# A change to a kernel

A Trainium2 kernel in Tile for eight cores. Each change is traced through the code before it is run; then its result is given, and at the end why.

## The inputs

From the reference program:

~~~python
kernel_name = 'mk_metaformer_d2_conv_nchw256_r4_5c0ffc'
~~~

The reference program's inputs, by name, type and shape, before any split over the cores:

~~~text
x: bfloat16 [4, 64, 56, 56]
L0_conv_conv1_w: bfloat16 [16, 64]
L0_conv_bn_gamma: bfloat16 [16]
L0_conv_bn_beta: bfloat16 [16]
L0_conv_bn_mean: bfloat16 [16]
L0_conv_bn_var: bfloat16 [16]
L0_conv_conv2_w: bfloat16 [196, 16]
L0_conv_conv2_b: bfloat16 [196]
L0_ffn_gate_w: bfloat16 [64, 16]
L0_ffn_gate_b: bfloat16 [16]
L0_ffn_w1: bfloat16 [16, 64, 128]
L0_ffn_w2: bfloat16 [16, 64, 128]
L0_ffn_w3: bfloat16 [16, 128, 64]
L1_conv_S1s: bfloat16 [48, 64, 3, 3]
L1_conv_S2s: bfloat16 [6, 72, 64]
L1_conv_U1s: bfloat16 [6, 8, 64]
L1_conv_U2s: bfloat16 [432, 64, 3, 3]
L1_conv_bias: bfloat16 [64]
L1_ffn_U_i: bfloat16 [64, 64]
L1_ffn_V_i: bfloat16 [64, 64]
L1_ffn_b_i: bfloat16 [64]
L1_ffn_U_f: bfloat16 [64, 64]
L1_ffn_V_f: bfloat16 [64, 64]
L1_ffn_b_f: bfloat16 [64]
L1_ffn_U_c: bfloat16 [64, 64]
L1_ffn_V_c: bfloat16 [64, 64]
L1_ffn_b_c: bfloat16 [64]
L1_ffn_U_o: bfloat16 [64, 64]
L1_ffn_V_o: bfloat16 [64, 64]
L1_ffn_b_o: bfloat16 [64]
~~~

## The kernel

This version passes the check below.

~~~python
import numpy as np
from concourse import bass, mybir
from concourse.masks import make_identity
BF = mybir.dt.bfloat16
F32 = mybir.dt.float32
H16 = mybir.dt.float16
F32R = mybir.dt.float32r
AF = mybir.ActivationFunctionType
OP = mybir.AluOpType
AX = mybir.AxisListType
W = 49
L = 7
NCH = 56
FR = 17
IR = 23
CR = 15
RC = [(0, 9), (9, 8)]
def input_shard_spec():
    return {"x": (("core_a", "core_b"), None, None, None)}
class _Ctx:
    pass
def _layernorm(k, src, parts):
    nc, ps, sb = k.nc, k.ps, k.sb
    for lo, n, dst, eps in parts:
        xc = ps.tile([128, 512], F32, tag="ps", name="xc")
        nc.tensor.matmul(xc[:, :n], lhsT=k.cen[:], rhs=src(lo, n), start=True, stop=True)
        sq = sb.tile([128, 512], F32R, tag="sq", name="sq")
        nc.scalar.activation(sq[:, :n], xc[:, :n], AF.Square)
        var = ps.tile([128, 512], F32, tag="ps", name="var")
        nc.tensor.matmul(var[:, :n], lhsT=k.avg32[:], rhs=sq[:, :n], start=True, stop=True)
        ve = sb.tile([128, 512], F32, tag="ve", name="ve")
        nc.scalar.activation(ve[:, :n], var[:, :n], AF.Identity, bias=eps[:])
        rstd = sb.tile([128, 512], F32, tag="rstd", name="rstd")
        nc.gpsimd.tensor_tensor(rstd[:, :n], ve[:, :n], k.mh[:].to_broadcast([128, n]), OP.pow)
        a, b = xc[:, :n], rstd[:, :n]
        if len(dst.shape) == 3:
            a = a.rearrange("p (r c) -> p r c", c=56)
            b = b.rearrange("p (r c) -> p r c", c=56)
        nc.vector.tensor_tensor(dst, a, b, OP.mult)
def _plan(units, dve0=0.0, act0=0.0, pool0=0.0):
    d, a, p = dve0, act0, pool0
    res = []
    for n, can2x, act_pre in units:
        a += act_pre
        opts = [(d + (120 + n) / 0.96, "D")]
        ea = a + 60 + n / 1.1
        if can2x:
            opts.append((max(d, ea) + (58 + n / 2) / 0.96, "V"))
        opts.append((max(p, ea) + 2.04 * n, "P"))
        t, w = min(opts)
        if w == "D":
            d = t
        else:
            a = ea
            if w == "V":
                d += (58 + n / 2) / 0.96
            else:
                p = t
        res.append(w)
    return res
def kernel(tc, ins, outs):
    nc = tc.nc
    out = outs[0]
    k = _Ctx()
    k.nc = nc
    with (
        tc.sbuf_pool(name="const", bufs=1) as cp,
        tc.sbuf_pool(name="work", bufs=3) as sb,
    ):
        k.sb = sb
        pid = nc.sync.partition_id()
        half = nc.sync.snap(pid % 2)
        x3b = cp.tile([128, CR * 56], F32, name="x3")
        tn = cp.tile([128, CR * 56], H16, name="tn")
        x3 = x3b
        mask = cp.tile([128, 2], F32, name="mask")
        UU = cp.tile([128, 3, 128], BF, name="UU")
        VV = cp.tile([128, 3, 128], BF, name="VV")
        BB = cp.tile([3, 128], BF, name="BB")
        sel = cp.tile([3, 3 * NCH], BF, name="sel")
        with tc.psum_pool(name="ps", bufs=6) as ps, tc.psum_pool(name="acc", bufs=2) as pacc:
            k.ps = ps
            _front(tc, k, ins, cp, sb, ps, pacc, half, mask, UU, VV, BB, sel, x3, tn)
        _recurrence(tc, k, out, cp, sb, mask, UU, VV, BB, sel, x3, tn)
def _front(tc, k, ins, cp, sb, ps, pacc, half, mask, UU, VV, BB, sel, x3, tn):
    nc = k.nc
    xin = cp.tile([128, IR, 56], BF, name="xin")
    x = ins["x"]
    nc.sync.dma_start(out=xin[0:64, 5:23, :], in_=x[0, :, bass.ds(half * 28, 18), :])
    nc.sync.dma_start(out=xin[64:128, 0:19, :], in_=x[0, :, bass.ds(half * 28 + 9, 19), :])
    nc.sync.dma_start(out=xin[0:64, 0:5, :], in_=x[0, :, bass.ds(half * 23, 5), :])
    nc.sync.dma_start(out=xin[64:128, 19:23, :], in_=x[0, :, bass.ds(half * 24 + 28, 4), :])
    w2n = cp.tile([98, 2, 16], BF, name="w2n")
    nc.scalar.dma_start(out=w2n[:], in_=ins["L0_conv_conv2_w"][:, :].rearrange("(t r) j -> r t j", t=2))
    c1n = cp.tile([16, 128], BF, name="c1n")
    for g in range(2):
        nc.scalar.dma_start(out=c1n[:, g * 64:g * 64 + 64], in_=ins["L0_conv_conv1_w"][:, :])
    b2n = cp.tile([98, 2], BF, name="b2n")
    with nc.allow_non_contiguous_dma(reason="small weights"):
        nc.scalar.dma_start(out=b2n[:], in_=ins["L0_conv_conv2_b"][:].rearrange("(t r) -> r t", t=2))
    bn = cp.tile([16, 4], BF, name="bn")
    for i, nm in enumerate(("gamma", "beta", "mean", "var")):
        nc.gpsimd.dma_start(out=bn[:, i:i + 1], in_=ins["L0_conv_bn_" + nm][:].rearrange("(p o) -> p o", o=1))
    mk = np.ones((2, 128, 2), np.float32)
    mk[0, :64, 0] = 0.0
    mk[1, 64:, 1] = 0.0
    masktab = nc.inline_tensor(mk.reshape(2, 256), name="masktab")
    nc.sync.dma_start(out=mask[:], in_=masktab[bass.ds(half, 1), :].rearrange("o (p t) -> (o p) t", t=2))
    ident = cp.tile([128, 128], BF, name="ident")
    make_identity(nc, ident[:])
    avg = cp.tile([128, 128], BF, name="avg")
    nc.vector.memset(avg[:], 0.0)
    nc.vector.memset(avg[0:64, 0:64], 1.0 / 64)
    nc.vector.memset(avg[64:128, 64:128], 1.0 / 64)
    k.cen = cp.tile([128, 128], BF, name="cen")
    nc.vector.tensor_tensor(k.cen[:], ident[:], avg[:], OP.subtract)
    k.avg32 = cp.tile([128, 128], F32R, name="avg32")
    nc.vector.tensor_copy(k.avg32[:], avg[:])
    k.mh = cp.tile([128, 1], F32, name="mh")
    nc.vector.memset(k.mh[:], -0.5)
    eps6 = cp.tile([128, 1], F32, name="eps6")
    nc.vector.memset(eps6[:], 1e-6)
    eps5 = cp.tile([128, 1], F32, name="eps5")
    nc.vector.memset(eps5[:], 1e-5)
    warm = cp.tile([128, 1], F32, name="warm")
    nc.scalar.activation(warm[:], eps5[:], AF.Silu)
    xn = cp.tile([128, IR, 62], H16, name="xn")
    nc.vector.memset(xn[:, :, 0:3], 0.0)
    nc.vector.memset(xn[:, :, 59:62], 0.0)
    idh = cp.tile([128, 128], H16, name="idh")
    nc.vector.tensor_copy(idh[:], ident[:])
    s17 = cp.tile([32, 128], F32, name="s17")
    nc.vector.memset(s17[:], 0.0)
    for q in range(4):
        nc.vector.tensor_copy(s17[:, q * 32:q * 32 + 16], ident[0:32, 0:16])
    for c in (48, 112):
        nc.vector.tensor_copy(s17[:, c:c + 1], ident[0:32, 16:17])
    w1lhs = cp.tile([128, 128], BF, name="w1lhs")
    nc.vector.memset(w1lhs[:], 0.0)
    tp = ps.tile([128, 512], F32, tag="ps", name="tp")
    nc.tensor.matmul(tp[:, 0:16], lhsT=c1n[:], rhs=ident[0:16, 0:16], start=True, stop=True)
    for g in range(2):
        pp = slice(64 * g, 64 * g + 64)
        for q in (g, g + 2):
            nc.vector.tensor_copy(w1lhs[pp, q * 32:q * 32 + 16], tp[pp, 0:16])
    w2r = cp.tile([98, 2, 2, 128], BF, name="w2r")
    nc.gpsimd.memset(w2r[:], 0.0)
    for h in range(2):
        for q in (h, h + 2):
            nc.gpsimd.tensor_copy(w2r[:, :, h, q * 32:q * 32 + 16], w2n[:])
        for c in (48, 112):
            nc.gpsimd.tensor_copy(w2r[:, :, h, c:c + 1], b2n[:].unsqueeze(2))
    w2t = cp.tile([128, 2, 196], BF, name="w2t")
    for h in range(2):
        tp = ps.tile([128, 512], F32, tag="ps", name="tp")
        for t in range(2):
            nc.tensor.matmul(tp[:, t * 98:(t + 1) * 98], lhsT=w2r[:, t, h, :], rhs=ident[0:98, 0:98], start=True, stop=True)
        nc.scalar.activation(w2t[:, h, :], tp[:, 0:196], AF.Copy)
    w2full = cp.tile([128, 49, 128], BF, name="w2full")
    w2v = w2t[:].rearrange("p h (g t) -> p t (h g)", g=4)
    for eng, t0, t1 in ((nc.vector, 0, 8), (nc.scalar, 8, 24), (nc.gpsimd, 24, 37), (nc.vector, 37, 49)):
        o = w2full[:, t0:t1, :].rearrange("p t (q c) -> p t q c", c=16)
        i = w2v[:, t0:t1, :].unsqueeze(3).to_broadcast([128, t1 - t0, 8, 16])
        if eng is nc.scalar:
            eng.activation(o, i, AF.Copy)
        else:
            eng.tensor_copy(o, i)
    bnp = cp.tile([32, 2], F32, name="bnp")
    nc.vector.memset(bnp[:, 0:1], 0.0)
    nc.vector.memset(bnp[:, 1:2], 1.0)
    bnf = cp.tile([16, 4], F32, name="bnf")
    nc.vector.tensor_copy(bnf[:], bn[:])
    nc.vector.tensor_scalar(bnp[0:16, 0:1], bnf[:, 3:4], 1e-5, None, OP.add)
    nc.gpsimd.tensor_tensor(bnp[0:16, 0:1], bnp[0:16, 0:1], k.mh[0:16], OP.pow)
    nc.vector.tensor_tensor(bnp[0:16, 0:1], bnp[0:16, 0:1], bnf[:, 0:1], OP.mult)
    nc.vector.tensor_tensor(bnp[0:16, 1:2], bnp[0:16, 0:1], bnf[:, 2:3], OP.mult)
    nc.vector.tensor_tensor(bnp[0:16, 1:2], bnf[:, 1:2], bnp[0:16, 1:2], OP.subtract)
    tp = ps.tile([128, 512], F32, tag="ps", name="tp")
    nc.tensor.matmul(tp[:, 0:2], lhsT=s17[:], rhs=bnp[:], start=True, stop=True)
    bns = cp.tile([128, 2], F32, name="bns")
    nc.vector.tensor_copy(bns[:], tp[:, 0:2])
    chunks = [(0, 8), (8, 8), (16, 7)]
    _layernorm(
        k, lambda lo, n: xin[:, lo // 56:(lo + n) // 56, :].rearrange("p r c -> p (r c)"),
        [(a * 56, n * 56, xn[:, a:a + n, 3:59], eps6) for a, n in chunks],
    )
    nc.vector.tensor_scalar(xn[:, 0:5, :], xn[:, 0:5, :], mask[:, 0:1], None, OP.mult)
    nc.vector.tensor_scalar(xn[:, 19:23, :], xn[:, 19:23, :], mask[:, 1:2], None, OP.mult)
    rr = cp.tile([128, FR, 56], H16, name="rr")
    accs = [pacc.tile([128, 512], F32, tag="acc", name=f"acc{i}") for i in range(2)]
    for r0, nr in RC:
        p1 = ps.tile([128, 512], F32, tag="ps", name="p1")
        nc.tensor.matmul(p1[:, :nr * 56], lhsT=w1lhs[:], rhs=xn[:, r0 + 3:r0 + 3 + nr, 3:59], start=True, stop=True)
        nc.scalar.activation(
            rr[:, r0:r0 + nr, :].rearrange("p r c -> p (r c)"), p1[:, :nr * 56], AF.Relu,
            bias=bns[:, 1:2], scale=bns[:, 0:1],
        )
    gw = cp.tile([128, 32], BF, name="gw")
    nc.gpsimd.memset(gw[:], 0.0)
    W1 = cp.tile([128, 16, 128], BF, name="W1")
    W2 = cp.tile([128, 16, 128], BF, name="W2")
    for p0 in (0, 64):
        nc.sync.dma_start(out=gw[p0:p0 + 64, p0 // 4:p0 // 4 + 16], in_=ins["L0_ffn_gate_w"][:, :])
        nc.sync.dma_start(out=W1[p0:p0 + 64], in_=ins["L0_ffn_w1"][:, :, :].rearrange("e d h -> d e h"))
        nc.sync.dma_start(out=W2[p0:p0 + 64], in_=ins["L0_ffn_w2"][:, :, :].rearrange("e d h -> d e h"))
    W3 = cp.tile([128, 16, 64], BF, name="W3")
    nc.sync.dma_start(out=W3[:], in_=ins["L0_ffn_w3"][:, :, :].rearrange("e h o -> h e o"))
    gb = cp.tile([119, 16], BF, name="gb")
    nc.sync.dma_start(out=gb[:], in_=ins["L0_ffn_gate_b"][:].rearrange("(o e) -> o e", o=1).to_broadcast([119, 16]))
    u2 = cp.tile([108, 4, 576], BF, name="u2")
    nc.sync.dma_start(out=u2[:], in_=ins["L1_conv_U2s"][:, :, :, :].rearrange("(q r) c a b -> r q (c a b)", q=4))
    s1 = cp.tile([48, 576], BF, name="s1")
    nc.sync.dma_start(out=s1[:], in_=ins["L1_conv_S1s"][:, :, :, :].rearrange("r c a b -> r (c a b)"))
    s2 = cp.tile([108, 4, 64], BF, name="s2")
    nc.sync.dma_start(out=s2[:], in_=ins["L1_conv_S2s"][:, :, :].rearrange("t r o -> (t r) o").rearrange("(q r) o -> r q o", q=4))
    u1 = cp.tile([48, 64], BF, name="u1")
    nc.sync.dma_start(out=u1[:], in_=ins["L1_conv_U1s"][:, :, :].rearrange("t r o -> (t r) o"))
    cbias = cp.tile([128, 1], BF, name="cbias")
    for p0 in (0, 64):
        nc.sync.dma_start(out=cbias[p0:p0 + 64, :], in_=ins["L1_conv_bias"][:].rearrange("(p o) -> p o", o=1))
    cbf = cp.tile([128, 1], F32, name="cbf")
    wc = cp.tile([128, 9, 128], BF, name="wc")
    selb = np.zeros((3, 3, NCH), np.float32)
    for i, sc in enumerate((0.5, 1.0, 0.5)):
        selb[i, i, :] = sc
    seltab = nc.inline_tensor(selb.reshape(3, 3 * NCH).copy(), name="seltab")
    self32 = cp.tile([3, 3 * NCH], F32, name="self32")
    cn = cp.tile([128, FR, 58], H16, name="cn")
    nc.gpsimd.memset(UU[:], 0.0)
    nc.gpsimd.memset(VV[:], 0.0)
    for i, g in enumerate("ico"):
        for p0 in (0, 64):
            nc.sync.dma_start(out=UU[p0:p0 + 64, i, p0:p0 + 64], in_=ins["L1_ffn_U_" + g][:, :])
            nc.sync.dma_start(out=VV[p0:p0 + 64, i, p0:p0 + 64], in_=ins["L1_ffn_V_" + g][:, :])
            nc.sync.dma_start(out=BB[i:i + 1, p0:p0 + 64], in_=ins["L1_ffn_b_" + g][:].rearrange("(o n) -> o n", o=1))
    nc.sync.dma_start(out=self32[:], in_=seltab[:, :])
    units = []
    for tap in range(49):
        for ci, (r0, nr) in enumerate(RC):
            units.append((nr * 56, (tap % 7) % 2 == 0, 0.0))
    plan = _plan(units)
    for tap in range(49):
        ky, kx = divmod(tap, 7)
        wps = []
        for ci, (r0, nr) in enumerate(RC):
            n = nr * 56
            pp = slice(64 * ci, 64 * ci + 64)
            wp = ps.tile([128, 512], F32, tag="ps", name="wp")
            nc.tensor.matmul(wp[:, :n], lhsT=w2full[pp, tap, :], rhs=rr[pp, r0:r0 + nr, :].rearrange("p r c -> p (r c)"), start=True, stop=True)
            wps.append(wp)
        for ci, (r0, nr) in enumerate(RC):
            n = nr * 56
            path = plan[tap * 2 + ci]
            wp = wps[ci]
            pr = sb.tile([128, 512], H16, tag="pr", name="pr", bufs=8)
            xs = xn[:, r0 + ky:r0 + ky + nr, kx:kx + 56]
            p3 = pr[:, :n].rearrange("p (r c) -> p r c", c=56)
            if path == "D":
                nc.vector.tensor_tensor(p3, wp[:, :n].rearrange("p (r c) -> p r c", c=56), xs, OP.mult)
            else:
                we = sb.tile([128, 512], H16, tag="we", name="we", bufs=6)
                nc.scalar.activation(we[:, :n], wp[:, :n], AF.Copy)
                eng = nc.vector if path == "V" else nc.gpsimd
                eng.tensor_tensor(p3, we[:, :n].rearrange("p (r c) -> p r c", c=56), xs, OP.mult)
            nc.tensor.matmul(accs[ci][:, :n], lhsT=idh[:], rhs=pr[:, :n], start=(tap == 0), stop=(tap == 48))
    x1 = cp.tile([128, FR * 56], F32, name="x1")
    x1b = cp.tile([128, FR * 56], H16, name="x1b")
    for (r0, nr), acc in zip(RC, accs):
        lo, n = r0 * 56, nr * 56
        xs = xin[:, r0 + 3:r0 + 3 + nr, :].rearrange("p r c -> p (r c)")
        nc.vector.tensor_tensor(x1[:, lo:lo + n], acc[:, :n], xs, OP.add)
        nc.scalar.activation(x1b[:, lo:lo + n], x1[:, lo:lo + n], AF.Copy)
    nc.vector.tensor_copy(cbf[:], cbias[:])
    nc.gpsimd.memset(wc[:], 0.0)
    nc.gpsimd.memset(cn[:, :, 0:1], 0.0)
    nc.gpsimd.memset(cn[:, :, 57:58], 0.0)
    nc.vector.tensor_copy(sel[:], self32[:])
    for i, (su, sv) in enumerate(((0.5, 0.25), (1.0, 0.5), (0.5, 0.25))):
        if su != 1.0:
            nc.gpsimd.tensor_scalar_mul(UU[:, i, :], UU[:, i, :], su)
        nc.gpsimd.tensor_scalar_mul(VV[:, i, :], VV[:, i, :], sv)
    for t0, nt in ((0, 5), (5, 4)):
        wp = ps.tile([128, 512], F32, tag="ps", name="wcp")
        for t in range(nt):
            for q in range(5):
                src = s1[:, :] if q == 4 else u2[:, q, :]
                kk = 48 if q == 4 else 108
                l = src.rearrange("p (c t) -> p t c", t=9)[:, t0 + t, :]
                nc.tensor.matmul(wp[0:64, t * 64:(t + 1) * 64], lhsT=l, rhs=(u1[:] if q == 4 else s2[:, q, :]), start=(q == 0), stop=(q == 4))
        for g in range(2):
            pp = slice(g * 64, (g + 1) * 64)
            nc.scalar.activation(
                wc[pp, t0:t0 + nt, g * 64:(g + 1) * 64], wp[0:64, 0:nt * 64].rearrange("p (t o) -> p t o", o=64), AF.Copy, scale=1.0 / 12
            )
    fch = [(r0 * 56, nr * 56) for r0, nr in RC]
    gwp = ps.tile([128, 512], F32, tag="ps", name="gwp")
    nc.tensor.matmul(gwp[:, 0:32], lhsT=k.cen[:], rhs=gw[:], start=True, stop=True)
    gwc = cp.tile([128, 32], F32, name="gwc")
    nc.scalar.activation(gwc[:], gwp[:, 0:32], AF.Copy)
    av2 = cp.tile([128, 2], F32, name="av2")
    nc.gpsimd.memset(av2[:], 0.0)
    nc.gpsimd.memset(av2[0:64, 0:1], 1.0 / 64)
    nc.gpsimd.memset(av2[64:128, 1:2], 1.0 / 64)
    t1 = cp.tile([128, FR * 56], H16, name="t1")
    xq = cp.tile([128, FR * 56], F32, name="xq")
    for lo, n in fch:
        xc = ps.tile([128, 512], F32, tag="ps", name="xc")
        nc.tensor.matmul(xc[:, :n], lhsT=k.cen[:], rhs=x1b[:, lo:lo + n], start=True, stop=True)
        nc.scalar.activation(xq[:, lo:lo + n], xc[:, :n], AF.Square)
        sq = sb.tile([128, 512], F32R, tag="sq", name="sq")
        nc.scalar.activation(sq[:, :n], xc[:, :n], AF.Square)
        var = ps.tile([128, 512], F32, tag="ps", name="var")
        nc.tensor.matmul(var[:, :n], lhsT=k.avg32[:], rhs=sq[:, :n], start=True, stop=True)
        ve = sb.tile([128, 512], F32, tag="ve", name="ve")
        nc.scalar.activation(ve[:, :n], var[:, :n], AF.Identity, bias=eps5[:])
        rstd = sb.tile([128, 512], F32, tag="rstd", name="rstd")
        nc.gpsimd.tensor_tensor(rstd[:, :n], ve[:, :n], k.mh[:].to_broadcast([128, n]), OP.pow)
        nc.vector.tensor_tensor(t1[:, lo:lo + n], xc[:, :n], rstd[:, :n], OP.mult)
    lg = ps.tile([128, 512], F32, tag="ps", name="lg")
    for t in range(8):
        ts = slice(t * 119, (t + 1) * 119)
        nc.tensor.matmul(lg[0:119, t * 32:(t + 1) * 32], lhsT=x1[:, ts], rhs=gwc[:], start=True, stop=True)
        nc.tensor.matmul(lg[0:119, 256 + t * 2:258 + t * 2], lhsT=xq[:, ts], rhs=av2[:], start=True, stop=True)
    vt = cp.tile([119, 16], F32, name="vt")
    nc.vector.tensor_scalar(vt[:], lg[0:119, 256:272], 1e-5, None, OP.add)
    nc.gpsimd.tensor_tensor(vt[:], vt[:], k.mh[0:119].to_broadcast([119, 16]), OP.pow)
    lgs = cp.tile([119, 16, 16], F32, name="lgs")
    nc.vector.tensor_tensor(
        lgs[:], lg[0:119, 0:256].rearrange("p (t e) -> p t e", e=16), vt[:].unsqueeze(2).to_broadcast([119, 16, 16]), OP.mult
    )
    nc.vector.tensor_tensor(lgs[:], lgs[:], gb[:].unsqueeze(1).to_broadcast([119, 16, 16]), OP.add)
    m8 = cp.tile([119, 16, 8], F32, name="m8")
    for t in range(16):
        nc.vector.max(m8[:, t, :], lgs[:, t, :])
    df = cp.tile([119, 16], F32, name="df")
    nc.vector.tensor_tensor(df[:], m8[:, :, 0], m8[:, :, 1], OP.subtract)
    th = cp.tile([119, 16], F32, name="th")
    nc.scalar.activation(th[:], df[:], AF.Tanh, scale=0.5)
    d2 = cp.tile([119, 16], F32, name="d2")
    nc.vector.tensor_scalar(d2[:], th[:], -0.5, 0.5, OP.mult, OP.add)
    sl = cp.tile([119, 16, 16], F32, name="sl")
    dm = cp.tile([119, 16, 16], F32, name="dm")
    nc.vector.tensor_tensor(sl[:], lgs[:], m8[:, :, 1:2].to_broadcast([119, 16, 16]), OP.is_ge)
    nc.vector.tensor_tensor(dm[:], lgs[:], m8[:, :, 0:1].to_broadcast([119, 16, 16]), OP.is_ge)
    nc.vector.tensor_tensor(sl[:], sl[:], d2[:].unsqueeze(2).to_broadcast([119, 16, 16]), OP.mult)
    nc.vector.tensor_tensor(dm[:], dm[:], th[:].unsqueeze(2).to_broadcast([119, 16, 16]), OP.mult)
    dd = cp.tile([119, 16, 16], H16, name="dd")
    nc.vector.tensor_tensor(dd[:], dm[:], sl[:], OP.add)
    dT = cp.tile([32, FR * 56], H16, name="dT")
    tp = ps.tile([128, 1024], H16, tag="ps", name="tpd")
    for t in range(8):
        nc.tensor.transpose(tp[0:32, t * 120:t * 120 + 119], dd[:, 2 * t:2 * t + 2, :].rearrange("p g e -> p (g e)"), idh[0:119, 0:119])
    nc.vector.tensor_copy(dT[:].rearrange("p (t n) -> p t n", n=119), tp[0:32, 0:960].rearrange("p (t n) -> p t n", n=120)[:, :, 0:119])
    dram = nc.dram_tensor("dscr", [32, FR * 56], H16)
    nc.sync.dma_start(out=dram[:, :], in_=dT[:])
    xd = cp.tile([128, 16, FR * 56], H16, name="xd")
    EB = 4
    for e in range(0, 16, EB):
        for g in range(2):
            eng = nc.sync
            eng.dma_start(
                out=xd[g * 64:(g + 1) * 64, e:e + EB, :].rearrange("p e n -> p (e n)"),
                in_=dram[g * 16 + e:g * 16 + e + EB, :].rearrange("(o e) n -> o (e n)", o=1).to_broadcast([64, EB * FR * 56]),
            )
    oacc = [pacc.tile([128, 512], F32, tag="acc", name=f"oacc{i}") for i in range(2)]
    fu = [(e, ci, g) for e in range(16) for ci in range(2) for g in range(2)]
    plan = _plan([(fch[ci][1], True, 460.0) for e, ci, g in fu], dve0=9000.0, pool0=9000.0 + 16000.0)
    stiles = {}
    LEAD = 26
    for j in range(len(fu) + LEAD):
        if j < len(fu):
            e, ci, g = u = fu[j]
            lo, n = fch[ci]
            pp = slice(g * 64, (g + 1) * 64)
            h1 = ps.tile([128, 512], F32, tag="ps", name="h1")
            nc.tensor.matmul(h1[:, :n], lhsT=W1[pp, e, :], rhs=t1[pp, lo:lo + n], start=True, stop=True)
            s = sb.tile([128, 512], H16, tag="s", name="s", bufs=32)
            nc.scalar.activation(s[:, :n], h1[:, :n], AF.Silu)
            stiles[u] = s
        i = j - LEAD
        if i < 0:
            continue
        e, ci, g = u = fu[i]
        lo, n = fch[ci]
        pp = slice(g * 64, (g + 1) * 64)
        if ci == 0 and g == 0:
            eng = nc.gpsimd if e >= 4 else nc.vector
            eng.tensor_tensor(xd[:, e, :], xd[:, e, :], t1[:], OP.mult)
        h2 = ps.tile([128, 512], F32, tag="ps", name="h2")
        nc.tensor.matmul(h2[:, :n], lhsT=W2[pp, e, :], rhs=xd[pp, e, lo:lo + n], start=True, stop=True)
        s = stiles[u]
        hd = sb.tile([128, 512], H16, tag="hd", name="hd", bufs=6)
        if plan[i] == "D":
            nc.vector.tensor_tensor(hd[:, :n], h2[:, :n], s[:, :n], OP.mult)
        else:
            he = sb.tile([128, 512], H16, tag="we", name="he", bufs=6)
            nc.scalar.activation(he[:, :n], h2[:, :n], AF.Copy)
            (nc.vector if plan[i] == "V" else nc.gpsimd).tensor_tensor(hd[:, :n], he[:, :n], s[:, :n], OP.mult)
        nc.tensor.matmul(oacc[ci][pp, :n], lhsT=W3[:, e, :], rhs=hd[:, :n], start=(e == 0), stop=(e == 15))
    x2 = cp.tile([128, FR * 56], F32, name="x2")
    x2b = cp.tile([128, FR * 56], H16, name="x2b")
    for (lo, n), oa in zip(fch, oacc):
        nc.vector.tensor_tensor(x2[:, lo:lo + n], oa[:, :n], x1[:, lo:lo + n], OP.add)
        nc.scalar.activation(x2b[:, lo:lo + n], x2[:, lo:lo + n], AF.Copy)
    _layernorm(
        k, lambda lo, n: x2b[:, lo:lo + n],
        [(lo, n, cn[:, lo // 56:(lo + n) // 56, 1:57], eps6) for lo, n in fch],
    )
    nc.vector.tensor_scalar(cn[:, 0:2, :], cn[:, 0:2, :], mask[:, 0:1], None, OP.mult)
    nc.vector.tensor_scalar(cn[:, 16:17, :], cn[:, 16:17, :], mask[:, 1:2], None, OP.mult)
    x3b = cp.tile([128, CR * 56], H16, name="x3b")
    cch = [(0, 7), (7, 8)]
    for r0, nr in cch:
        n = nr * 56
        cpn = ps.tile([128, 512], F32, tag="ps", name="cpn")
        for tap in range(9):
            dy, dx = divmod(tap, 3)
            nc.tensor.matmul(
                cpn[:, :n], lhsT=wc[:, tap, :], rhs=cn[:, r0 + dy:r0 + dy + nr, dx:dx + 56],
                start=(tap == 0), stop=(tap == 8),
            )
        lo = r0 * 56
        nc.vector.scalar_tensor_tensor(x3[:, lo:lo + n], cpn[:, :n], cbf[:], x2[:, 56 + lo:56 + lo + n], OP.add, OP.add)
        nc.scalar.activation(x3b[:, lo:lo + n], x3[:, lo:lo + n], AF.Copy)
    _layernorm(
        k, lambda lo, n: x3b[:, lo:lo + n],
        [(r0 * 56, nr * 56, tn[:, r0 * 56:(r0 + nr) * 56], eps5) for r0, nr in cch],
    )
def _recurrence(tc, k, out, cp, sb, mask, UU, VV, BB, sel, x3, tn):
    nc = k.nc
    tnk = tn[:].rearrange("p (k l) -> p k l", l=L)
    Hb = cp.tile([128, 2 * NCH, L], H16, name="Hb")
    st = []
    for g in range(2):
        hw = cp.tile([128, NCH], H16, name=f"hw{g}")
        C = cp.tile([128, NCH], H16, name=f"C{g}")
        Q = cp.tile([128, NCH], H16, name=f"Q{g}")
        for t in (hw, C, Q):
            nc.vector.memset(t[:], 0.0)
        st.append([hw, C, Q, hw[:]])
    with tc.psum_pool(name="lp", bufs=2) as lp:
        for s in range(W + L):
            for g in range(2):
                hw, C, Q, hcur = st[g]
                c0 = g * NCH + 1 + s // L
                xt = tnk[:, c0:c0 + NCH, s % L]
                pig = lp.tile([128, 512], F32, tag=f"ig{g}", name="pig")
                po = lp.tile([128, 512], F32, tag=f"o{g}", name="po")
                nc.tensor.matmul(pig[:, 0:2 * NCH], lhsT=BB[:], rhs=sel[:, 0:2 * NCH], start=True, stop=False)
                nc.tensor.matmul(po[:, 0:NCH], lhsT=BB[:], rhs=sel[:, 2 * NCH:3 * NCH], start=True, stop=False)
                dst = [pig[:, 0:NCH], pig[:, NCH:2 * NCH], po[:, 0:NCH]]
                for q in range(3):
                    nc.tensor.matmul(dst[q], lhsT=UU[:, q, :], rhs=xt, start=False, stop=False)
                for q in range(3):
                    nc.tensor.matmul(dst[q], lhsT=VV[:, q, :], rhs=hcur, start=False, stop=(q > 0))
                G = sb.tile([128, 2, NCH], H16, tag=f"G{g}", name="G")
                nc.scalar.activation(G[:].rearrange("p g n -> p (g n)"), pig[:, 0:2 * NCH], AF.Tanh)
                O = sb.tile([128, NCH], H16, tag=f"O{g}", name="O")
                nc.scalar.activation(O[:], po[:, 0:NCH], AF.Tanh)
                P = sb.tile([128, NCH], H16, tag=f"P{g}", name="P")
                nc.vector.scalar_tensor_tensor(P[:], G[:, 0, :], 1.0, G[:, 1, :], OP.add, OP.mult)
                nc.vector.tensor_tensor(C[:], P[:], Q[:], OP.add)
                T = sb.tile([128, NCH], H16, tag=f"T{g}", name="T")
                nc.scalar.activation(T[:], C[:], AF.Tanh, scale=0.5)
                O1 = sb.tile([128, NCH], H16, tag=f"O1{g}", name="O1")
                nc.vector.tensor_scalar(O1[:], O[:], 1.0, None, OP.add)
                hcur = hw[:] if s < W else Hb[:, g * NCH:(g + 1) * NCH, s - W]
                nc.vector.tensor_tensor(hcur, O1[:], T[:], OP.mult)
                if g == 0 and s < W and (s + 1) % L == 0:
                    ch = (W - (s + 1)) // L
                    nc.vector.tensor_scalar(hw[:, ch:ch + 1], hw[:, ch:ch + 1], mask[:, 0:1], None, OP.mult)
                    nc.vector.tensor_scalar(C[:, ch:ch + 1], C[:, ch:ch + 1], mask[:, 0:1], None, OP.mult)
                if s < W + L - 1:
                    nc.vector.scalar_tensor_tensor(Q[:], hcur, 0.5, C[:], OP.mult, OP.mult)
                st[g][3] = hcur
    of = out[:, :, :, :].rearrange("b c h w -> b c (h w)")
    N2 = NCH * L
    for g in range(2):
        res = cp.tile([128, N2], BF, name=f"res{g}")
        nc.vector.scalar_tensor_tensor(
            res[:], Hb[:, g * NCH:(g + 1) * NCH, :].rearrange("p k l -> p (k l)"), 0.5, x3[:, 56 + g * N2:56 + (g + 1) * N2], OP.mult, OP.add
        )
        every = cp.tile([128, 8, N2], BF, name=f"every{g}")
        with tc.collective(replica_groups=[list(range(8))], shared_outs=[every[:]], sems=1) as cc:
            (recv,) = cc.sems
            cc.remote_dma_broadcast_einops(every[:], res[:], remote_sem=recv, repeat="R p f -> S p R f")
            cc.wait_inc(recv, 16, acquire=[every[:]])
        for pg in range(2):
            for hf in range(2):
                eng = nc.sync if pg == 0 else nc.scalar
                lo = hf * 1568 + pg * 784 + g * N2
                eng.dma_start(
                    out=of[:, :, lo:lo + N2].rearrange("b c n -> c b n"),
                    in_=every[pg * 64:(pg + 1) * 64, :, :].rearrange("p (b h) n -> p b h n", h=2)[:, :, hf, :],
                )
~~~

## The check

Each version is built for the chip and then run in the instruction-level simulator with its race detector on. The run must end, and the outputs must be finite and agree with the reference within bounds. A version can fail by a data race, a semaphore race, a deadlock, NaN or inf, wrong values, a read of memory that it has not written, or a refusal by the build. The simulator fills memory that was never written with NaN and refuses most reads of bytes that still belong to an earlier tile. Tile gives a tile its slot at its first write; tiles of one tag take their slots in the order in which the code first writes them, while other ready work may be reordered; a deadlock over slots is found when the kernel is built.

## Change 1, to the kernel above

~~~diff
--- before.py
+++ after.py
@@ -19,24 +19,37 @@
     return {"x": (("core_a", "core_b"), None, None, None)}
 class _Ctx:
     pass
-def _layernorm(k, src, parts):
+def _layernorm(k, src, parts, keep_sq=None):
     nc, ps, sb = k.nc, k.ps, k.sb
+    xcs, lnvs = [], []
     for lo, n, dst, eps in parts:
         xc = ps.tile([128, 512], F32, tag="ps", name="xc")
         nc.tensor.matmul(xc[:, :n], lhsT=k.cen[:], rhs=src(lo, n), start=True, stop=True)
+        if keep_sq is not None:
+            nc.scalar.activation(keep_sq[:, lo:lo + n], xc[:, :n], AF.Square)
         sq = sb.tile([128, 512], F32R, tag="sq", name="sq")
         nc.scalar.activation(sq[:, :n], xc[:, :n], AF.Square)
         var = ps.tile([128, 512], F32, tag="ps", name="var")
         nc.tensor.matmul(var[:, :n], lhsT=k.avg32[:], rhs=sq[:, :n], start=True, stop=True)
-        ve = sb.tile([128, 512], F32, tag="ve", name="ve")
-        nc.scalar.activation(ve[:, :n], var[:, :n], AF.Identity, bias=eps[:])
+        xcs.append((xc, var))
+    for (lo, n, dst, eps), (xc, var) in zip(parts, xcs):
+        lnv = sb.tile([128, 512], F32, tag="lnv", name="lnv")
+        nc.scalar.activation(lnv[:, :n], var[:, :n], AF.Ln, bias=eps[:])
+        lnvs.append(lnv)
+    return xcs, lnvs
+def _layernorm_out(k, parts, xcs, lnvs):
+    nc, sb = k.nc, k.sb
+    for (lo, n, dst, eps), (xc, var), lnv in zip(parts, xcs, lnvs):
         rstd = sb.tile([128, 512], F32, tag="rstd", name="rstd")
-        nc.gpsimd.tensor_tensor(rstd[:, :n], ve[:, :n], k.mh[:].to_broadcast([128, n]), OP.pow)
+        nc.scalar.activation(rstd[:, :n], lnv[:, :n], AF.Exp, scale=-0.5)
         a, b = xc[:, :n], rstd[:, :n]
         if len(dst.shape) == 3:
             a = a.rearrange("p (r c) -> p r c", c=56)
             b = b.rearrange("p (r c) -> p r c", c=56)
         nc.vector.tensor_tensor(dst, a, b, OP.mult)
+    k.last = rstd
+def _preload(k, func, after):
+    k.nc.scalar.activation(k.warm[0:after.shape[0]], after, func, scale=0.0, bias=k.eps5[0:after.shape[0], :])
 def _plan(units, dve0=0.0, act0=0.0, pool0=0.0):
     d, a, p = dve0, act0, pool0
     res = []
@@ -116,14 +129,13 @@
     nc.vector.tensor_tensor(k.cen[:], ident[:], avg[:], OP.subtract)
     k.avg32 = cp.tile([128, 128], F32R, name="avg32")
     nc.vector.tensor_copy(k.avg32[:], avg[:])
-    k.mh = cp.tile([128, 1], F32, name="mh")
-    nc.vector.memset(k.mh[:], -0.5)
     eps6 = cp.tile([128, 1], F32, name="eps6")
     nc.vector.memset(eps6[:], 1e-6)
     eps5 = cp.tile([128, 1], F32, name="eps5")
     nc.vector.memset(eps5[:], 1e-5)
-    warm = cp.tile([128, 1], F32, name="warm")
-    nc.scalar.activation(warm[:], eps5[:], AF.Silu)
+    k.eps5 = eps5
+    k.warm = cp.tile([128, 1], F32, name="warm")
+    _preload(k, AF.Ln, eps5[:])
     xn = cp.tile([128, IR, 62], H16, name="xn")
     nc.vector.memset(xn[:, :, 0:3], 0.0)
     nc.vector.memset(xn[:, :, 59:62], 0.0)
@@ -170,8 +182,12 @@
     nc.vector.memset(bnp[:, 1:2], 1.0)
     bnf = cp.tile([16, 4], F32, name="bnf")
     nc.vector.tensor_copy(bnf[:], bn[:])
-    nc.vector.tensor_scalar(bnp[0:16, 0:1], bnf[:, 3:4], 1e-5, None, OP.add)
-    nc.gpsimd.tensor_tensor(bnp[0:16, 0:1], bnp[0:16, 0:1], k.mh[0:16], OP.pow)
+    nc.scalar.activation(bnp[0:16, 0:1], bnf[:, 3:4], AF.Ln, bias=eps5[0:16, :])
+    chunks = [(0, 8), (8, 8), (16, 7)]
+    parts = [(a * 56, n * 56, xn[:, a:a + n, 3:59], eps6) for a, n in chunks]
+    mid = _layernorm(k, lambda lo, n: xin[:, lo // 56:(lo + n) // 56, :].rearrange("p r c -> p (r c)"), parts)
+    nc.scalar.activation(bnp[0:16, 0:1], bnp[0:16, 0:1], AF.Exp, scale=-0.5)
+    _layernorm_out(k, parts, *mid)
     nc.vector.tensor_tensor(bnp[0:16, 0:1], bnp[0:16, 0:1], bnf[:, 0:1], OP.mult)
     nc.vector.tensor_tensor(bnp[0:16, 1:2], bnp[0:16, 0:1], bnf[:, 2:3], OP.mult)
     nc.vector.tensor_tensor(bnp[0:16, 1:2], bnf[:, 1:2], bnp[0:16, 1:2], OP.subtract)
@@ -179,11 +195,6 @@
     nc.tensor.matmul(tp[:, 0:2], lhsT=s17[:], rhs=bnp[:], start=True, stop=True)
     bns = cp.tile([128, 2], F32, name="bns")
     nc.vector.tensor_copy(bns[:], tp[:, 0:2])
-    chunks = [(0, 8), (8, 8), (16, 7)]
-    _layernorm(
-        k, lambda lo, n: xin[:, lo // 56:(lo + n) // 56, :].rearrange("p r c -> p (r c)"),
-        [(a * 56, n * 56, xn[:, a:a + n, 3:59], eps6) for a, n in chunks],
-    )
     nc.vector.tensor_scalar(xn[:, 0:5, :], xn[:, 0:5, :], mask[:, 0:1], None, OP.mult)
     nc.vector.tensor_scalar(xn[:, 19:23, :], xn[:, 19:23, :], mask[:, 1:2], None, OP.mult)
     rr = cp.tile([128, FR, 56], H16, name="rr")
@@ -263,6 +274,8 @@
                 eng = nc.vector if path == "V" else nc.gpsimd
                 eng.tensor_tensor(p3, we[:, :n].rearrange("p (r c) -> p r c", c=56), xs, OP.mult)
             nc.tensor.matmul(accs[ci][:, :n], lhsT=idh[:], rhs=pr[:, :n], start=(tap == 0), stop=(tap == 48))
+        if tap == 40:
+            _preload(k, AF.Ln, pr[:, 0:1])
     x1 = cp.tile([128, FR * 56], F32, name="x1")
     x1b = cp.tile([128, FR * 56], H16, name="x1b")
     for (r0, nr), acc in zip(RC, accs):
@@ -303,27 +316,18 @@
     nc.gpsimd.memset(av2[64:128, 1:2], 1.0 / 64)
     t1 = cp.tile([128, FR * 56], H16, name="t1")
     xq = cp.tile([128, FR * 56], F32, name="xq")
-    for lo, n in fch:
-        xc = ps.tile([128, 512], F32, tag="ps", name="xc")
-        nc.tensor.matmul(xc[:, :n], lhsT=k.cen[:], rhs=x1b[:, lo:lo + n], start=True, stop=True)
-        nc.scalar.activation(xq[:, lo:lo + n], xc[:, :n], AF.Square)
-        sq = sb.tile([128, 512], F32R, tag="sq", name="sq")
-        nc.scalar.activation(sq[:, :n], xc[:, :n], AF.Square)
-        var = ps.tile([128, 512], F32, tag="ps", name="var")
-        nc.tensor.matmul(var[:, :n], lhsT=k.avg32[:], rhs=sq[:, :n], start=True, stop=True)
-        ve = sb.tile([128, 512], F32, tag="ve", name="ve")
-        nc.scalar.activation(ve[:, :n], var[:, :n], AF.Identity, bias=eps5[:])
-        rstd = sb.tile([128, 512], F32, tag="rstd", name="rstd")
-        nc.gpsimd.tensor_tensor(rstd[:, :n], ve[:, :n], k.mh[:].to_broadcast([128, n]), OP.pow)
-        nc.vector.tensor_tensor(t1[:, lo:lo + n], xc[:, :n], rstd[:, :n], OP.mult)
+    parts = [(lo, n, t1[:, lo:lo + n], eps5) for lo, n in fch]
+    mid = _layernorm(k, lambda lo, n: x1b[:, lo:lo + n], parts, keep_sq=xq)
     lg = ps.tile([128, 512], F32, tag="ps", name="lg")
     for t in range(8):
         ts = slice(t * 119, (t + 1) * 119)
         nc.tensor.matmul(lg[0:119, t * 32:(t + 1) * 32], lhsT=x1[:, ts], rhs=gwc[:], start=True, stop=True)
         nc.tensor.matmul(lg[0:119, 256 + t * 2:258 + t * 2], lhsT=xq[:, ts], rhs=av2[:], start=True, stop=True)
     vt = cp.tile([119, 16], F32, name="vt")
-    nc.vector.tensor_scalar(vt[:], lg[0:119, 256:272], 1e-5, None, OP.add)
-    nc.gpsimd.tensor_tensor(vt[:], vt[:], k.mh[0:119].to_broadcast([119, 16]), OP.pow)
+    nc.scalar.activation(vt[:], lg[0:119, 256:272], AF.Ln, bias=eps5[0:119, :])
+    nc.scalar.activation(vt[:], vt[:], AF.Exp, scale=-0.5)
+    _layernorm_out(k, parts, *mid)
+    _preload(k, AF.Silu, k.last[:, 0:1])
     lgs = cp.tile([119, 16, 16], F32, name="lgs")
     nc.vector.tensor_tensor(
         lgs[:], lg[0:119, 0:256].rearrange("p (t e) -> p t e", e=16), vt[:].unsqueeze(2).to_broadcast([119, 16, 16]), OP.mult
@@ -374,7 +378,7 @@
             pp = slice(g * 64, (g + 1) * 64)
             h1 = ps.tile([128, 512], F32, tag="ps", name="h1")
             nc.tensor.matmul(h1[:, :n], lhsT=W1[pp, e, :], rhs=t1[pp, lo:lo + n], start=True, stop=True)
-            s = sb.tile([128, 512], H16, tag="s", name="s", bufs=32)
+            s = sb.tile([128, 512], H16, tag="s", name="s", bufs=30)
             nc.scalar.activation(s[:, :n], h1[:, :n], AF.Silu)
             stiles[u] = s
         i = j - LEAD
@@ -397,15 +401,16 @@
             nc.scalar.activation(he[:, :n], h2[:, :n], AF.Copy)
             (nc.vector if plan[i] == "V" else nc.gpsimd).tensor_tensor(hd[:, :n], he[:, :n], s[:, :n], OP.mult)
         nc.tensor.matmul(oacc[ci][pp, :n], lhsT=W3[:, e, :], rhs=hd[:, :n], start=(e == 0), stop=(e == 15))
+    _preload(k, AF.Ln, stiles[fu[-1]][:, 0:1])
     x2 = cp.tile([128, FR * 56], F32, name="x2")
     x2b = cp.tile([128, FR * 56], H16, name="x2b")
     for (lo, n), oa in zip(fch, oacc):
         nc.vector.tensor_tensor(x2[:, lo:lo + n], oa[:, :n], x1[:, lo:lo + n], OP.add)
         nc.scalar.activation(x2b[:, lo:lo + n], x2[:, lo:lo + n], AF.Copy)
-    _layernorm(
-        k, lambda lo, n: x2b[:, lo:lo + n],
-        [(lo, n, cn[:, lo // 56:(lo + n) // 56, 1:57], eps6) for lo, n in fch],
-    )
+    parts = [(lo, n, cn[:, lo // 56:(lo + n) // 56, 1:57], eps6) for lo, n in fch]
+    mid = _layernorm(k, lambda lo, n: x2b[:, lo:lo + n], parts)
+    _layernorm_out(k, parts, *mid)
+    _preload(k, AF.Ln, k.last[:, 0:1])
     nc.vector.tensor_scalar(cn[:, 0:2, :], cn[:, 0:2, :], mask[:, 0:1], None, OP.mult)
     nc.vector.tensor_scalar(cn[:, 16:17, :], cn[:, 16:17, :], mask[:, 1:2], None, OP.mult)
     x3b = cp.tile([128, CR * 56], H16, name="x3b")
@@ -422,10 +427,10 @@
         lo = r0 * 56
         nc.vector.scalar_tensor_tensor(x3[:, lo:lo + n], cpn[:, :n], cbf[:], x2[:, 56 + lo:56 + lo + n], OP.add, OP.add)
         nc.scalar.activation(x3b[:, lo:lo + n], x3[:, lo:lo + n], AF.Copy)
-    _layernorm(
-        k, lambda lo, n: x3b[:, lo:lo + n],
-        [(r0 * 56, nr * 56, tn[:, r0 * 56:(r0 + nr) * 56], eps5) for r0, nr in cch],
-    )
+    parts = [(r0 * 56, nr * 56, tn[:, r0 * 56:(r0 + nr) * 56], eps5) for r0, nr in cch]
+    mid = _layernorm(k, lambda lo, n: x3b[:, lo:lo + n], parts)
+    _layernorm_out(k, parts, *mid)
+    _preload(k, AF.Tanh, k.last[:, 0:1])
 def _recurrence(tc, k, out, cp, sb, mask, UU, VV, BB, sel, x3, tn):
     nc = k.nc
     tnk = tn[:].rearrange("p (k l) -> p k l", l=L)
~~~

### Trace

1. The diff in order.
 - `_layernorm` gains `keep_sq`, leaves `xc` and `var` live in tag "ps", writes tag "lnv" in place of "ve", and returns lists.
 - `_layernorm_out` is new: Exp into "rstd", multiply into `dst`, and `k.last`.
 - `_preload` is new: a one-column activation into `k.warm`.
 - `k.mh` goes; `k.eps5` and `k.warm` arrive.
 - The `bnp` rsqrt becomes Ln and Exp, and the first layernorm moves up before the `bns` matmul.
 - A preload at tap 40 reads `pr`.
 - The inlined second layernorm becomes calls, with `lg` and `vt` between the halves.
 - Tag "s" goes from 32 to 30 slots.
 - A preload reads the last `s` tile.
 - The third and fourth layernorms are split, each followed by a preload.

2. Does any read of `k.mh` survive? Its uses were the pow in `_layernorm`, the pow on `bnp`, the pow in the inlined block and the pow on `vt`. All four lines are deleted. The local `eps5` and `eps6` still exist before their users, and `k.eps5 = eps5` comes before the first `_preload`. Names close.

3. PSUM slots in the first layernorm. The pool has `bufs=6` for tag "ps". First writes run: tp (w1), tp (h=0), tp (h=1), xc0, var0, xc1, var1, xc2, var2, tp (bns). Can the split hold more than six tiles? All three parts pass through the first loop before any Ln, so six tiles are live at var2: 3 xc plus 3 var. The three earlier `tp` tiles are read by `tensor_copy` into `w1lhs` and by the two `w2t` activations, none of which depends on the layernorm. var1 follows xc1, the sixth, and needs the first `tp` slot; var2 needs the third. Those get free.
 The next tile, the `tp` for `bns`, needs a seventh first write. Its slot comes from xc0, freed by the mult in `_layernorm_out`, or from var0, freed by Ln 0. Neither waits for `bns`: the Ln needs only var and eps, Exp only lnv. The fit is exact and no cycle forms.

4. PSUM slots in the second. Two parts give xc0, var0, xc1, var1, then `lg`: five. Before them `wcp` is freed by the `wc` activations and `gwp` by the `gwc` activation, both earlier in the code and independent of the layernorm. The `lg` matmuls read `x1`, `gwc`, `xq` and `av2`; none needs a later slot. `tpd` is the sixth, and by then var0 and var1 have been read by Ln. In the third and fourth there are four tiles, and in the fourth the `cpn` tiles are already drained into `x3`. Six suffice in every place.

5. SBUF slots. "sq", "lnv" and "rstd" take the pool default of 3. In the first layernorm three lnv tiles wait together: lnv0, lnv1, lnv2, exactly three. Each is freed by its Exp. rstd0 to rstd2 also fit, and `k.last` is rstd2 or rstd1, read by `_preload` on the line right after in three of the four calls; after the first call no preload reads it. No newer rstd is written before that read, so it never sees another tile's bytes.

6. Space. "ve" at 3 × 2048 bytes leaves and "lnv" at 3 × 2048 enters; "s" drops 2 × 1024 bytes; `mh` leaves. `warm` existed before. The total shrinks.

7. Tag "s" at 30 with `LEAD = 26`. At j=0 to 25 nothing is consumed; at j=26 unit 0 is consumed after s26 is written, so 27 are live. At j=30 the tile needs a freed slot; s0 was last read in iteration 26. At j=63 it needs one too; s33 was last read at iteration 59. The multiply that reads the tile 30 back is always four trips earlier. The last trip is j=89, i=63. Could the preload of `stiles[fu[-1]]` read a recycled slot? Unit 63 is the last "s" ever written, so its slot keeps its bytes. Column 0 was written by Silu over `[:, :n]`.

8. Preload at tap 40. After the inner loop `pr` is the ci=1 tile of tap 40, written on `p3` over columns 0 to 447. Column 0 is therefore written. The tag has 8 slots, two tiles per tap, and the release includes this reader. The activation computes Ln(0·x + 1e-5), finite as long as x is finite, and a product in fp16 of a normalised value and a small weight is. The Ln reader waits only on `pr`, and creates no cycle with ACT's later `we` copies.

9. Preload operands: `after.shape[0]` is 128 in each call, `k.warm[0:128]` is [128,1] and the bias is [128,1] F32. The output is SBUF. The Trainium skill's ScalarE page allows immediate scale with a per-partition bias pointer, so the form is legal. `k.warm` is rewritten but never read; its writers are all ACT and Tile orders them.

10. The `bnp` chain. `bnf[:, 3:4]` is written by `tensor_copy` from `bn`; the Ln writes `bnp[0:16, 0:1]` after the memset, Exp with scale -0.5 rewrites it in place, and the three VectorE ops follow. exp(-0.5·ln(v+1e-5)) equals the earlier pow. Rows 16 to 31 keep the memset values 0 and 1, as `s17` expects. The ACT-to-DVE crossings are tracked by Tile.

11. Is Ln fed something non-positive? `var` is an average of squares by `avg32`, which has only 0 and 1/64, so it is at least 0, and eps is added as bias. `lg[0:119, 256:272]` is `xq` against `av2`, also non-negative, plus 1e-5. Batch-norm variance went through a -0.5 power in the same sum, so a positive value is already required there. No NaN comes from this.

12. `vt` and `lg`. Columns 256 to 271 are read by ACT in the Ln, while DVE reads columns 0 to 255 of that bank for `lgs`. A same-bank read by two engines collides according to the skill's PSUM page. Here `lgs` also reads `vt`, which comes from the Exp after the Ln, so the DVE read is after the ACT one. The PE writes precede both under Tile. Similarly xc is read by ACT Square, then by DVE mult through sq, var, lnv and rstd.

13. `keep_sq=xq` writes `xq[:, lo:lo + n]` for lo=0, n=504 and lo=504, n=448, 952 columns in all, and the `lg` slices reach 8·119 = 952. Every column is written before use. `t1` is written by `_layernorm_out` before the W1 matmuls read it. `xn` is complete before the two mask multiplies, since the call sits earlier still. For a 3-D `dst`, `a` and `b` are rearranged with c=56 as before.

14. Tables: Ln and Exp, Silu and Tanh need few sets; the build places a load before each function that needs one, so a preload that names the wrong set would cost time only. Ln and Exp rounding in fp32 is small against bf16 and fp16 data; a router tie flipping is remote.

15. Forecast: the riskiest access is the six-deep hold of "ps" in the first layernorm, closed by the three Ln activations depending only on tiles that already own slots. No fault was found, so a pass is expected; the residue is accuracy of the Ln/Exp path.

Verdict before the run: it passes the check (chance of passing: 90 in 100).

### Result

The version passed the check.

## Why change 1 passed

A near version produced NaN or inf:

~~~text
concourse.bass_interp.WorkerFailure: Worker process crashed during simulation: 1 (exit code 1), 2 (exit code 1), 3 (exit code 1), 4 (exit code 1), 5 (exit code 1), 6 (exit code 1), 7 (exit code 1), 8 (exit code 1)
Worker 1 raised bass_rust.NonfiniteError: dt.float16@pr_824_set:[[512, 128], [1, 1]]_acted has 63 nan elements, 49.21875%
(The other workers' errors are in this exception's `raised`, and on stderr.)
~~~

From that version to this one:

~~~diff
--- before.py
+++ after.py
@@ -50,5 +50,5 @@
     k.last = rstd
 def _preload(k, func, after):
-    k.nc.scalar.activation(k.warm[:], after, func)
+    k.nc.scalar.activation(k.warm[0:after.shape[0]], after, func, scale=0.0, bias=k.eps5[0:after.shape[0], :])
 def _plan(units, dve0=0.0, act0=0.0, pool0=0.0):
     d, a, p = dve0, act0, pool0
@@ -134,4 +134,5 @@
     eps5 = cp.tile([128, 1], F32, name="eps5")
     nc.vector.memset(eps5[:], 1e-5)
+    k.eps5 = eps5
     k.warm = cp.tile([128, 1], F32, name="warm")
     _preload(k, AF.Ln, eps5[:])
~~~

The easiest place to break was not a slot but the sign of what `_preload` feeds to `AF.Ln`. At tap 40 the call is `_preload(k, AF.Ln, pr[:, 0:1])`, and `pr` holds signed products. The line that keeps it right is `k.nc.scalar.activation(k.warm[0:after.shape[0]], after, func, scale=0.0, bias=k.eps5[0:after.shape[0], :])`. By the ScalarE page, an activation computes func(scale * in + bias), so a finite `after` gives Ln(1e-5). `after` remains only as the dependency.

The near version called `k.nc.scalar.activation(k.warm[:], after, func)`, which takes Ln of the raw value. Its message reports a 128-partition, one-column access of `pr` with 63 NaN elements, and 63/128 is 49.21875%. That fits negative column values in about half the partitions; the message names the tile but not the call, and the tap 40 call is the only one in the code that takes a single column of `pr`. `k.eps5 = eps5` follows the memset of `eps5` and comes before the first preload, so the bias tile is written when it is read.

`_preload(k, AF.Ln, stiles[fu[-1]][:, 0:1])` reads Silu outputs, which can also be negative. The same scale and bias protect it; its failure without them was not run. `k.warm` is never read, so the NaN would not have reached an output.

On a chip. No chip run of this version is shown, and a pass in the simulator leaves that open.

The trace in hindsight. The forecast was right. Step 8 decided it, with "Ln(0·x + 1e-5), finite as long as x is finite". Step 3 is false in "needs a seventh first write": in its own list the `bns` `tp` is the tenth first write, after three `tp`, three `xc` and three `var`; it would be a seventh live tile. Its conclusion stands. Step 7 checked the slot of the last `s` tile but not the sign of its values under Ln; step 8's scale and bias cover that. Step 15 named the six-deep hold of "ps" as riskiest, while the near run failed on the preload input. The pass settles the doubts on slots and names when the kernel is built, and the doubt on Ln/Exp accuracy in the simulator only.

To carry over. When a dummy activation that loads a table reads live data only for ordering, check that its function is defined on that data, or that the data is finite and a zero scale and a positive constant bias replace the value.
